# A change to a kernel

A Trainium2 kernel in Tile. Each change is traced through the code before it is run; then its result is given, and at the end why.

## The inputs

From the reference program:

~~~python
kernel_name = 'mk_gnn_preln_d1_gnn_r8_08bc4e'
_drawn_inputs = setup_inputs
def setup_inputs(seed: int=0):
    np.random.seed(seed)
    _w = jnp.asarray
    def _rec_inputs():
        import jax
        import jax.numpy as jnp
        _gk = jax.random.key(seed)
        x = -0.0003713 + 1 * jax.random.normal(jax.random.fold_in(_gk, 1), (12500, 128), jnp.float32)
        _s = jax.random.randint(jax.random.fold_in(_gk, 2), (200000,), 0, 12500, jnp.int32)
        _d = jax.random.randint(jax.random.fold_in(_gk, 3), (200000,), 0, 12500, jnp.int32)
        _loop = jnp.arange(12500, dtype=jnp.int32)
        src = jnp.concatenate([_s, _d, _loop])
        dst = jnp.concatenate([_d, _s, _loop])
        _o = jnp.argsort(dst, stable=True)
        src = src[_o]
        dst = dst[_o]
        edge_attr_48 = -4.21973e-05 + 0.999841 * jax.random.normal(jax.random.fold_in(_gk, 12), (412500, 48), jnp.float32)
        return (x, src, dst, edge_attr_48)
    x, src, dst, edge_attr_48 = _rec_inputs()
    def _L0_gnn_setup():
        import jax, jax.numpy as jnp
        import numpy as np
        N_NODES = 12500
        N_EDGES = 200000
        NODE_DIM = 128
        EDGE_DIM = 48
        GLOBAL_DIM = 64
        N_GRAPHS = 64
        HIDDEN = 256
        key = jax.random.key(seed)
        ks = jax.random.split(key, 9)
        nodes = jax.random.normal(ks[0], (N_NODES, NODE_DIM), dtype=jnp.float32)
        edges = jax.random.normal(ks[1], (N_EDGES, EDGE_DIM), dtype=jnp.float32)
        edge_index = jax.random.randint(ks[2], (2, N_EDGES), 0, N_NODES, dtype=jnp.int64)
        batch = jnp.sort(jax.random.randint(ks[3], (N_NODES,), 0, N_GRAPHS, dtype=jnp.int64))
        graph_globals = jax.random.normal(ks[4], (N_GRAPHS, GLOBAL_DIM), dtype=jnp.float32)
        in_dim = NODE_DIM + EDGE_DIM + GLOBAL_DIM
        s1 = 1.0 / np.sqrt(in_dim)
        s2 = 1.0 / np.sqrt(HIDDEN)
        W1 = jax.random.uniform(ks[5], (in_dim, HIDDEN), minval=-s1, maxval=s1, dtype=jnp.float32)
        b1 = jax.random.uniform(ks[6], (HIDDEN,), minval=-s1, maxval=s1, dtype=jnp.float32)
        W2 = jax.random.uniform(ks[7], (HIDDEN, NODE_DIM), minval=-s2, maxval=s2, dtype=jnp.float32)
        b2 = jax.random.uniform(ks[8], (NODE_DIM,), minval=-s2, maxval=s2, dtype=jnp.float32)
        return {'nodes': nodes, 'edges': edges, 'edge_index': edge_index, 'batch': batch, 'graph_globals': graph_globals, 'W1': W1, 'b1': b1, 'W2': W2, 'b2': b2}
    _L0_gnn_all = _L0_gnn_setup()
    _L0_gnn_in = {k: v for k, v in _L0_gnn_all.items() if k in ('graph_globals', 'W1', 'b1', 'W2', 'b2')}
    del _L0_gnn_all
    return {'x': x, 'src': src, 'dst': dst, 'edge_attr_48': edge_attr_48, 'L0_gnn_graph_globals': _L0_gnn_in['graph_globals'], 'L0_gnn_W1': _L0_gnn_in['W1'], 'L0_gnn_b1': _L0_gnn_in['b1'], 'L0_gnn_W2': _L0_gnn_in['W2'], 'L0_gnn_b2': _L0_gnn_in['b2']}
def setup_inputs(seed=0):
    import zlib
    import numpy as np
    out = dict(_drawn_inputs(seed))
    spreads = {}
    factors = {'L0_gnn_b1': 4.149}
    for name, (base, spread) in spreads.items():
        noise = np.random.default_rng([zlib.crc32(name.encode()), seed]).standard_normal(out[name].shape)
        drawn = base * np.exp(spread * noise) if base else spread * noise
        out[name] = jnp.asarray(drawn.astype(out[name].dtype))
    for name, factor in factors.items():
        out[name] = (out[name] * factor).astype(out[name].dtype)
    return out
~~~

## The kernel

This version passes the check below. Parts that the changes do not touch are left out, as marked.

~~~python
from contextlib import ExitStack
import concourse.bass as bass
import concourse.tile as tile
from concourse import mybir
from concourse.bass import ds
from concourse._compat import with_exitstack
F32 = mybir.dt.float32
I32 = mybir.dt.int32
AF = mybir.ActivationFunctionType
OP = mybir.AluOpType
AX = mybir.AxisListType
DVE = mybir.EngineType.DVE
LANDED = mybir.DependencyInfo(mybir.DependencyClass.Sync, mybir.DependencyReason.DATA)
PSUM = bass.MemoryType.PSUM
P = 128
EPS = 1e-5
@with_exitstack
def kernel_body(
# ... lines 19 to 21 left out
    dst: bass.AP,
# ... lines 23 to 29 left out
):
    nc = tc.nc
    N, D = x.shape
    E, DE = edge_attr.shape
    G = graph_globals.shape[1]
    H = W1.shape[1]
    NH = H // P
    HI = 64
    K2 = HI + DE
    T = 6
    CE = P * T
    W = 32
    CH = P // W
    CS = 2 * CH
    ES = CS * CE
    BEFORE, SECOND, WP = 118, 102, 116
    WG = SECOND + WP
    NCH = E // CE
    NSF = NCH // CS
    TAIL = E - NCH * CE
    NS = NSF + 1
    assert NCH == NSF * CS + 1 and TAIL % T == 0 and 0 < TAIL
    TP = TAIL // T
# ... lines 53 to 55 left out
    NSP = -(-NS // PER) * PER
    HALF = (2 * CH + 1) * CE * N // (2 * E)
    LAST = (2 * NCH - 1) * CE * N // (2 * E)
    SLACK = 47
    def centre(s):
        return SPAN * (s // PER) + EACH * (s % PER) + HALF if s < NSF else LAST
    def low(s):
        return max(0, min(N - 1, centre(s) - SLACK))
    def high(s):
        return max(0, min(N - 1, centre(s) + SLACK))
    blocks = []
    n0 = 0
    if N % (4 * P):
        assert N % (4 * P) % 2 == 0 and N % (4 * P) <= 2 * P
        blocks.append((0, N % (4 * P) // 2, 2))
        n0 = N % (4 * P)
    while n0 < N:
        r = 4 if N - n0 > 4 * P else 2
        blocks.append((n0, P, r))
        n0 += r * P
    NBL = len(blocks)
    ready = [max(s for s in range(NS) if low(s) - BEFORE < a + m * r) for a, m, r in blocks]
    parts = [(0, 4 * CS)]
    while parts[-1][0] + parts[-1][1] < NCH:
        c0 = parts[-1][0] + parts[-1][1]
        parts.append((c0, min(P, NCH - c0)))
    const = ctx.enter_context(tc.tile_pool(name="const", bufs=1))
    rel = const.tile([P, NCH, T], F32)
    relt = const.tile([P, T], F32)
    aggT = const.tile([HI + DE, N + WG], F32)
    at_i = const.tile([1, NSP], I32)
    bad = const.tile([1, 1], I32)
    ident = const.tile([P, P], F32)
    iota = const.tile([P, P], F32)
    ones = const.tile([P, P], F32)
    eps = const.tile([P, 1], F32)
    over = const.tile([P, 1], F32)
    overp = const.tile([P, 1], F32)
    w1h = const.tile([D, H], F32)
    w1a = const.tile([P, H], F32)
    w1u = const.tile([G, H], F32)
    w2 = const.tile([P, NH, D], F32)
    b1_sb = const.tile([P, NH], F32)
    u = const.tile([G, 1], F32)
    b2_sb = const.tile([P, D], F32)
    bias = const.tile([P, NH], F32)
    def load_edges(e, c, n):
        return nc.sync.dma_start(
            e[:, :n], edge_attr[c * CE:(c + n) * CE].rearrange("(c p t) d -> p c (t d)", p=P, t=T))
    def load_tail(e):
        nc.sync.dma_start(e[:TP], edge_attr[NCH * CE:E].rearrange("(p t) d -> p (t d)", t=T))
    def rows_of(ap, a, m, r):
        return ap[a:a + m * r].rearrange("(p r) d -> p (r d)", r=r)
    def by_rows(m):
        k = m - m % 16
        return [(0, k)] + ([(k, m)] if k < m else [])
    fast = ExitStack()
    with fast:
        ep = fast.enter_context(tc.tile_pool(name="edges", bufs=22))
        ohp = fast.enter_context(tc.tile_pool(name="oh", bufs=3))
        dp = fast.enter_context(tc.tile_pool(name="dst", bufs=2))
        xp = fast.enter_context(tc.tile_pool(name="x", bufs=5))
        mp = fast.enter_context(tc.tile_pool(name="mlp", bufs=2))
        ps_agg = fast.enter_context(tc.tile_pool(name="ps_agg", bufs=2, space=PSUM))
        ps_p = fast.enter_context(tc.tile_pool(name="ps_p", bufs=2, space=PSUM))
        ps_t = fast.enter_context(tc.tile_pool(name="ps_t", bufs=1, space=PSUM))
        ps_h = fast.enter_context(tc.tile_pool(name="ps_h", bufs=2, space=PSUM))
        ps_o = fast.enter_context(tc.tile_pool(name="ps_o", bufs=1, space=PSUM))
        one = fast.enter_context(tc.tile_pool(name="once", bufs=1))
        NCK = 4 * len(parts) + 2
        chk = one.tile([P, NCK + 1], F32)
        cen = one.tile([1, NSP], F32)
        dev = one.tile([1, NSP], F32)
        devc = one.tile([1, NSP], F32)
        pos = one.tile([P, NS, 2], F32)
        wcol = one.tile([P, 2], F32)
        wi = one.tile([P, 1], I32)
        perm = one.tile([P, CH, P // CH], F32)
        quarter = one.tile([P, CH], F32)
        same_c = one.tile([P, CH, W], F32)
        same_h = one.tile([P, P // CH], F32)
        NSB = 3
        sums = [one.tile([P, 2, P], F32, name=f"sums{i}") for i in range(NSB)]
        edges, onehots, places, banks_s, banks_p = ({} for _ in range(5))
        xs, scale, shift, xbs, ht, hids, pos_o, outs, banks, dsts = ({} for _ in range(10))
# ... lines 141 to 147 stand in the diff
            di = dsts[i]
            sub = dp.tile([P, 1], F32, name="sub")
            mid = dp.tile([P, 1], F32, name="mid")
            nc.vector.tensor_scalar(sub[:rows], di[:rows, CE // 2:CE // 2 + 1], float(-W // 2), None, OP.add)
            df = dp.tile([P, CE], F32, name="df")
            nc.vector.tensor_scalar(df[:rows], di[:rows], sub[:rows], None, OP.subtract)
            nc.vector.tensor_scalar(mid[:rows], sub[:rows], float(W // 2), None, OP.add)
            dsts[i] = df, mid
        def own_and_ref(i):
            n, rows = parts[i][1] // CS, parts[i][1]
            df, mid = dsts[i]
            a = dp.tile([P, P // CH], F32, name="own")
            nc.vector.tensor_scalar(a[:rows, :2 * n], same_h[:rows, :2 * n], mid[:rows], None, OP.mult)
            b = dp.tile([P, P // CS, 2], F32, name="ref")
            nc.vector.tensor_scalar(
                b[:rows, :n], perm[:rows, 0].rearrange("k (s h) -> k s h", h=2)[:, :n, 1:2].to_broadcast([rows, n, 2]),
                mid[:rows], -1.0, OP.mult, OP.mult)
            dsts[i] = df, mid, a, b
        def middles(i):
            c0, rows = parts[i]
            n = rows // CS
            s0 = c0 // CS
            _, mid, a, b = dsts[i]
            pt = ps_t.tile([P, 512], F32, name="pt")
            nc.tensor.matmul(pt[:, :2 * n], same_c[:rows].rearrange("k c w -> k (c w)"), a[:rows, :2 * n],
                             start=True, stop=False, skip_group_check=True)
            nc.tensor.matmul(pt[:, :2 * n], ones[:rows], b[:rows, :n].rearrange("k s h -> k (s h)"),
                             start=False, stop=True, skip_group_check=True)
            row = P
            nc.tensor.matmul(pt[0:1, row:row + n], mid[:rows],
                             perm[:rows, 0].rearrange("k (s h) -> k s h", h=2)[:, :n, 1], start=False, stop=True,
                             skip_group_check=True)
            m = n
            if i == len(parts) - 1:
                nc.tensor.matmul(pt[0:1, row + n:row + n + 1], mid[:rows], perm[:rows, 0, 2 * n:2 * n + 1],
                                 start=False, stop=True, skip_group_check=True)
                m = n + 1
            nc.vector.tensor_tensor(pos[:, s0:s0 + n], pt[:, :2 * n].rearrange("p (s h) -> p s h", h=2),
                                    wcol[:, None, :].to_broadcast([P, n, 2]), OP.add)
            r = slice(s0, s0 + m)
            mf = dp.tile([1, P], F32, name="mf")
            nc.vector.tensor_tensor(dev[:, r], pt[0:1, row:row + m], cen[:, r], OP.subtract)
            nc.vector.tensor_scalar(devc[:, r], dev[:, r], float(-SLACK), float(SLACK), OP.max, OP.min)
            nc.vector.tensor_tensor(mf[:, :m], devc[:, r], cen[:, r], OP.add)
            nc.vector.tensor_scalar(at_i[:, r], mf[:, :m], 0.0, float(N - 1), OP.max, OP.min)
        def spread_dst(i, h):
            c0, rows = parts[i]
            dv = dsts[i][0].rearrange("c (p t) -> c t p", t=T)
            pool, name = (ps_o, "po") if h and not i else (ps_t, "pt")
            pt = pool.tile([P, 512], F32, name=name)
            for t in range(3):
                nc.tensor.transpose(pt[:, t * rows:(t + 1) * rows], dv[:rows, 3 * h + t, :], ident[:rows, :rows])
            nc.scalar.copy(
                rel[:, c0:c0 + rows, 3 * h:3 * h + 3].rearrange("p c t -> p t c"),
                pt[:, :3 * rows].rearrange("p (t c) -> p t c", t=3))
        def outside(v, n, m, col, most=over):
            sc = mp.tile([P, CE], F32, name="sc")
            nc.scalar.activation(sc[:n, :m], v, AF.Relu, scale=-1.0, accum_out=chk[:n, col:col + 1])
            nc.scalar.activation(sc[:n, :m], v, AF.Relu, bias=most[:n], accum_out=chk[:n, col + 1:col + 2])
        def check_dst(i):
            c0, rows = parts[i]
            outside(dsts[i][0][:rows], rows, CE, 4 * i)
# ... lines 210 to 227 stand in the diff
                nc.vector.tensor_tensor(
                    oh[:k, a:b], iota[:k, None, :W].to_broadcast([k, b - a, W]),
                    r[:, :, None].to_broadcast([k, b - a, W]), OP.is_equal)
            def chunks(a, b):
                compare(P, a * T, b * T, rel[:, s * CS + a:s * CS + b, :].rearrange("p c t -> p (c t)"))
            if s == NSF:
                chunks(0, 1)
                compare(TP, T, 2 * T, relt[:TP])
            elif s < 2:
                chunks(0, CH)
                chunks(CH, CS)
# ... lines 239 to 257 stand in the diff
            to = sums[s % NSB].rearrange("p h (u f) -> p h u f", u=2)[:k, h, :, :DE]
            ps = banks_s.pop(s)
            nc.scalar.copy(to, ps[:k, h, None, :].to_broadcast([k, h.stop - h.start, 2, DE]))
        def place_columns(s):
            po = ohp.tile([P, 2, WP], F32, name="place")
            nc.vector.tensor_tensor(po, iota[:, None, :WP].to_broadcast([P, 2, WP]),
                                    pos[:, s, :, None].to_broadcast([P, 2, WP]), OP.is_equal)
            places[s] = po
        def place(s):
            banks_p[s] = pp = ps_p.tile([P, 512], F32, name="pp")
            po = places.pop(s)
            whole = s < NSF
            k = P if whole else 2 * W
            for h in range(2) if whole else (1,):
                nc.tensor.matmul(pp[:HI + DE, SECOND * h:SECOND * h + WP], sums[s % NSB][:k, h, :HI + DE], po[:k, h],
                                 start=(h == 0 or not whole), stop=(h == 1), skip_group_check=True)
        def add(s):
            _, v = nc.values_load_multi_w_load_instructions(
                at_i[0:1, s:s + 1], engines=[DVE], min_val=low(s), max_val=high(s),
                skip_runtime_bounds_check_because="clamped to these on the chip")
            a = 0 if s < NSF else SECOND
            to = aggT[:, ds(v[0] + a, WG - a)]
            nc.vector.tensor_tensor(to, to, banks_p.pop(s)[:HI + DE, a:WG], OP.add)
        def load_x(j):
            a, m, r = blocks[j]
# ... lines 283 to 289 stand in the diff
            st = mp.tile([P, 4, 6], F32, name="st")
            mv = mp.tile([P, 4, 2], F32, name="mv", bufs=3)
            for q in range(r):
                nc.vector.bn_stats(st[:m, q, :], xs[j][:m, q, :])
            for q in range(r):
                nc.vector.bn_aggr(mv[:m, q, :], st[:m, q, :])
            scale[j] = st, mv
        def root(j):
            a, m, r = blocks[j]
            st, mv = scale[j]
            sc = mp.tile([P, 4], F32, name="sc4", bufs=3)
            nc.scalar.activation(sc[:m, :r], mv[:m, :r, 1], AF.Sqrt, bias=eps[:m])
            scale[j] = sc, mv
        def factors(j):
            a, m, r = blocks[j]
            sc, mv = scale[j]
            sh = mp.tile([P, 4], F32, name="sh4", bufs=3)
            nc.vector.reciprocal(sc[:m, :r], sc[:m, :r])
            nc.vector.scalar_tensor_tensor(sh[:m, :r], mv[:m, :r, 0], -1.0, sc[:m, :r], OP.mult, OP.mult)
            scale[j], shift[j] = sc, sh
        def plus_b2(j):
            a, m, r = blocks[j]
            xb = mp.tile([P, 4, D], F32, name="xb", bufs=4)
            nc.gpsimd.tensor_tensor(xb[:m, :r], xs[j][:m, :r], b2_sb[:m, None, :].to_broadcast([m, r, D]), OP.add)
            xbs[j] = xb
        def normal(j):
            a, m, r = blocks[j]
            xn = mp.tile([P, 4, D], F32, name="xn")
            for q in range(r):
                nc.scalar.activation(xn[:m, q], xs[j][:m, q], AF.Relu,
                                     bias=shift[j][:m, q:q + 1], scale=scale[j][:m, q:q + 1])
            ht[j] = xn
        def turn(j):
            a, m, r = blocks[j]
            pt = ps_t.tile([P, 512], F32, name="pt")
            for q in range(r):
                nc.tensor.transpose(pt[:, q * m:(q + 1) * m], ht[j][:m, q], ident[:m, :m])
            ht[j] = pt
        def keep(j):
            a, m, r = blocks[j]
            hT = mp.tile([P, 4 * P], F32, name="hT")
            nc.scalar.copy(hT[:, :m * r].rearrange("d (p r) -> d r p", r=r),
                           ht[j][:, :m * r].rearrange("d (r p) -> d r p", r=r))
            ht[j] = hT
        def bank(j, h):
            n = blocks[j][1] * blocks[j][2]
            small = n <= 256
# ... lines 337 to 348 stand in the diff
            for q in range(0, n, 256):
                w = min(256, n - q)
                for h in range(NH):
                    c = BEFORE + a + q
                    k = slice(0, DE) if n <= 256 else slice(HI * h, HI * h + DE)
                    nc.tensor.matmul(hids[j, h][:, q:q + w], w1a[k, h * P:(h + 1) * P], aggT[k, c:c + w],
                                     start=False, stop=True, skip_group_check=True)
        def relu(j):
            a, m, r = blocks[j]
            hids[j] = mp.tile([P, NH, 4, P], F32, name="hid")
# ... lines 359 to 368 stand in the diff
            a, m, r = blocks[j]
            ot = mp.tile([P, 4, D], F32, name="ot", bufs=3)
            nc.vector.tensor_tensor(ot[:m, :r], pos_o[j][:m, :r], xbs[j][:m, :r], OP.add)
            outs[j] = ot
        def store(j):
            a, m, r = blocks[j]
            ov = outs[j].rearrange("p r d -> p (r d)")[:, :r * D]
            for p0, p1 in by_rows(m):
                nc.gpsimd.dma_start(rows_of(out, a + p0 * r, p1 - p0, r), ov[p0:p1])
        def load_weights():
            nc.gpsimd.dma_start(w1h, W1[0:D])
            nc.gpsimd.dma_start(w1a[0:DE], W1[D:D + DE])
            nc.gpsimd.dma_start(w1a[HI:K2], W1[D:D + DE])
            nc.gpsimd.dma_start(w1u, W1[D + DE:D + DE + G])
            with nc.allow_non_contiguous_dma(reason="a few hundred numbers, once"):
                nc.gpsimd.dma_start(b1_sb, b1.rearrange("(a p) -> p a", p=P))
                nc.gpsimd.dma_start(u, graph_globals[0:1].rearrange("a g -> g a"))
            nc.gpsimd.dma_start(w2, W2.rearrange("(a p) d -> p a d", p=P))
            nc.gpsimd.dma_start(b2_sb, b2[None, :].to_broadcast([P, D]))
        def bias_of_globals():
            pv = ps_o.tile([P, 512], F32, name="po")
            for h in range(NH):
                nc.tensor.matmul(pv[:, h:h + 1], w1u[:, h * P:(h + 1) * P], u, start=True, stop=True)
            nc.vector.tensor_tensor(bias, pv[:, :NH], b1_sb, OP.add)
        def deviation():
            nc.vector.tensor_tensor(dev[:, :NS], dev[:, :NS], devc[:, :NS], OP.subtract)
            nc.vector.tensor_tensor(devc[:, :NS], dev[:, :NS], dev[:, :NS], OP.mult)
            nc.vector.tensor_reduce(chk[0:1, NCK:NCK + 1], devc[:, :NS], AX.X, OP.max)
        tail_di = one.tile([P, T], I32)
        tail_md = one.tile([P, 1], I32)
        def load_tail_dst():
            ta = NCH * CE
            at = ta - CE // 2
            with nc.allow_non_contiguous_dma(reason="84 numbers, once"):
                nc.sync.dma_start(tail_di[:TP], dst[ta:E].rearrange("(p t) -> p t", t=T))
                nc.sync.dma_start(tail_md[:TP], dst[None, at:at + 1].to_broadcast([TP, 1]))
        def tail_dst():
            sub = one.tile([P, 1], F32)
            nc.vector.tensor_scalar(sub[:TP], tail_md[:TP], float(-W // 4), None, OP.add)
            nc.vector.tensor_scalar(relt[:TP], tail_di[:TP], sub[:TP], None, OP.subtract)
# ... lines 409 to 417 stand in the diff
        AHEAD = 5
        EARLY = 2
        FLIGHT = 5
        LAG = 2
        with tc.manual_schedule():
            load_dst(0)
            nc.vector.memset(ident, 0.0)
            nc.vector.memset(perm, 0.0)
            nc.vector.memset(ones, 1.0)
            nc.gpsimd.affine_select(out=ident, in_=ident, compare_op=OP.not_equal, fill=1.0, base=0,
                                    pattern=[[-1, P]], channel_multiplier=1)
            nc.gpsimd.iota(iota, pattern=[[1, P]], base=0, channel_multiplier=0,
                           allow_small_or_imprecise_dtypes=True)
            nc.gpsimd.affine_select(out=perm, in_=perm, compare_op=OP.not_equal, fill=1.0, base=0,
                                    pattern=[[-1, CH], [-CH, P // CH]], channel_multiplier=1)
            nc.gpsimd.iota(wi, pattern=[[0, 1]], base=0, channel_multiplier=1)
            nc.gpsimd.iota(cen, pattern=[[SPAN, NSP // PER], [EACH, PER]], base=HALF, channel_multiplier=0,
                           allow_small_or_imprecise_dtypes=True)
            nc.gpsimd.memset(cen[:, NSF:NS], float(LAST))
            ZN = 16
            zw = -(-aggT.shape[1] // ZN)
            def zero(i):
                nc.gpsimd.memset(aggT[:, i * zw:min((i + 1) * zw, aggT.shape[1])], 0.0)
            zero(0)
            nc.vector.memset(eps, EPS)
            nc.vector.memset(over, float(1 - W))
            nc.vector.memset(overp, float(1 - WP))
            nc.vector.memset(chk, 0.0)
            for t in sums:
                nc.vector.memset(t, 0.0)
            warm = one.tile([P, 1], F32)
            nc.scalar.activation(warm, eps, AF.Sqrt, bias=eps)
# ... lines 450 to 463 stand in the diff
            nc.vector.tensor_reduce(same_h, perm.rearrange("k c a -> k a c"), AX.X, OP.add)
            nc.vector.tensor_single_scalar(wi, wi, W - 1, OP.bitwise_and)
            nc.vector.tensor_scalar(wcol[:, 0:1], wi, float(SECOND), None, OP.add)
            nc.vector.tensor_copy(wcol[:, 1:2], wi)
# ... lines 468 to 540 stand in the diff
        WA = HI
        BA = 100
        assert N % BA == 0
        with tc.tile_pool(name="any", bufs=1) as ap, tc.tile_pool(
            name="ps_any", bufs=1, space=PSUM
        ) as pp:
            lo_row = ap.tile([1, NCH + 1], I32, name="lo_row")
            hi_row = ap.tile([1, NCH + 1], I32, name="hi_row")
            nc.gpsimd.memset(aggT, 0.0)
            def limits(df, rows, c0):
                sp = ap.tile([P, 2], F32, name="sp")
                nc.vector.tensor_reduce(sp[:rows, 0:1], df, AX.X, OP.min)
                nc.vector.tensor_reduce(sp[:rows, 1:2], df, AX.X, OP.max)
                nc.vector.tensor_scalar(sp[:rows], sp[:rows], 0.0, float(N - 1), OP.max, OP.min)
                for s, row in ((0, lo_row), (1, hi_row)):
                    pr = pp.tile([1, P], F32, name="pr")
                    nc.tensor.transpose(pr[:, :rows], sp[:rows, s:s + 1], ident[:rows, :rows])
                    nc.vector.tensor_copy(row[:, c0:c0 + rows], pr[:, :rows])
                return sp
            for c0 in range(0, NCH, P):
                rows = min(P, NCH - c0)
                di = ap.tile([P, CE], I32, name="di2")
                nc.sync.dma_start(di[:rows], dst[c0 * CE:(c0 + rows) * CE].rearrange("(c e) -> c e", e=CE))
                df = ap.tile([P, CE], F32, name="df2")
                nc.vector.tensor_copy(df[:rows], di[:rows])
                sp = limits(df[:rows], rows, c0)
                nc.vector.tensor_scalar(df[:rows], df[:rows], sp[:rows, 0:1], None, OP.subtract)
                dv = df.rearrange("c (p t) -> c t p", t=T)
                for t in range(T):
                    pt = pp.tile([P, P], F32, name="pt2")
                    nc.tensor.transpose(pt[:, :rows], dv[:rows, t, :], ident[:rows, :rows])
                    nc.scalar.copy(rel[:, c0:c0 + rows, t], pt[:, :rows])
            ta = NCH * CE
            d1 = ap.tile([1, TAIL], I32, name="d1")
            nc.sync.dma_start(d1, dst[None, ta:E])
            f1 = ap.tile([1, TAIL], F32, name="f1")
            nc.vector.tensor_copy(f1, d1)
            sp = limits(f1, 1, NCH)
            nc.vector.tensor_scalar(f1, f1, sp[0:1, 0:1], None, OP.subtract)
            for t in range(T):
                pt = pp.tile([P, P], F32, name="pt2")
                nc.tensor.transpose(pt[:TP, :1], f1.rearrange("c (p t) -> c t p", t=T)[:, t, :], ident[:1, :1])
                nc.scalar.copy(relt[:TP, t:t + 1], pt[:TP, :1])
            def windows(e, r_view, c, k):
                lo, hi = [nc.values_load(row[0:1, c], min_val=0, max_val=N - 1,
                                         skip_runtime_bounds_check_because="clamped to 0..N-1 on the chip")
                          for row in (lo_row, hi_row)]
                r = ap.tile([P, T], F32, name="r")
                nc.vector.tensor_scalar(r[:k], r_view, float(WA), None, OP.add)
                with tc.For_i(lo, hi + 1, WA) as at:
                    at = nc.s_assert_within(at, 0, N - 1, skip_runtime_bounds_check_because="at most hi")
                    nc.vector.tensor_scalar(r[:k], r[:k], float(-WA), None, OP.add)
                    oh = ap.tile([P, T, WA], F32, name="oh2")
                    nc.vector.tensor_tensor(oh[:k], iota[:k, None, :WA].to_broadcast([k, T, WA]),
                                            r[:k, :, None].to_broadcast([k, T, WA]), OP.is_equal)
                    ps = pp.tile([DE, WA], F32, name="ps2")
                    for t in range(T):
                        nc.tensor.matmul(ps, e[:k, t * DE:(t + 1) * DE], oh[:k, t, :],
                                         start=(t == 0), stop=(t == T - 1))
                    to = aggT[:DE, ds(at + BEFORE, WA)]
                    nc.vector.tensor_tensor(to, to, ps, OP.add)
            with tc.For_i(0, NCH, 1) as c:
                e = ap.tile([P, T * DE], F32, name="e2")
                nc.sync.dma_start(e, edge_attr[ds(c * CE, CE)].rearrange("(p t) d -> p (t d)", t=T))
                windows(e, rel[:, ds(c, 1), :].rearrange("p c t -> p (c t)"), ds(c, 1), P)
            e = ap.tile([P, T * DE], F32, name="e3")
            load_tail(e)
            windows(e, relt[:TP], slice(NCH, NCH + 1), TP)
            with tc.For_i(0, N, BA) as a:
# ... lines 610 to 627 left out
                nc.vector.tensor_copy(ag[:DE], aggT[:DE, ds(a + BEFORE, BA)])
                hid = ap.tile([P, NH, BA], F32, name="hid2")
                for h in range(NH):
                    ph = pp.tile([P, BA], F32, name="ph2")
                    nc.tensor.matmul(ph, w1h[:, h * P:(h + 1) * P], hT, start=True, stop=False)
                    nc.tensor.matmul(ph, w1a[:DE, h * P:(h + 1) * P], ag[:DE], start=False, stop=True)
                    nc.scalar.activation(hid[:, h], ph, AF.Relu, bias=bias[:, h:h + 1])
                po = pp.tile([P, D], F32, name="po2")
                for h in range(NH):
                    nc.tensor.matmul(po[:BA], hid[:, h], w2[:, h], start=(h == 0), stop=(h == NH - 1))
                ot = ap.tile([P, D], F32, name="ot2")
                nc.vector.tensor_tensor(ot[:BA], po[:BA], xt[:BA], OP.add)
                nc.vector.tensor_tensor(ot[:BA], ot[:BA], b2_sb[:BA], OP.add)
                nc.sync.dma_start(out[ds(a, BA)], ot[:BA])
_INS = ["x", "dst", "edge_attr_48", "L0_gnn_graph_globals", "L0_gnn_W1", "L0_gnn_b1", "L0_gnn_W2", "L0_gnn_b2"]
_OUTS = [((12500, 128), "float32")]
def kernel(**inputs):
# ... lines 645 to 651 left out
    for name in _INS:
        a = _np.ascontiguousarray(inputs[name])
        arrays[f"in_{name}_dram"] = a
        args.append(nc.dram_tensor(f"in_{name}_dram", a.shape, _mybir.dt.from_np(a.dtype), kind="ExternalInput").ap())
    for i, (shape, dtype) in enumerate(_OUTS):
        dt = _mybir.dt.from_np(_np.dtype(dtype))
        args.append(nc.dram_tensor(f"out_{i}_dram", shape, dt, kind="ExternalOutput").ap())
# ... lines 659 to 663 left out
~~~

## The check

Each version is built for the chip and then run in the instruction-level simulator with its race detector on. The run must end, and the outputs must be finite and agree with the reference within bounds. A version can fail by a data race, a semaphore race, a deadlock, NaN or inf, wrong values, a read of memory that it has not written, or a refusal by the build. The simulator fills memory that was never written with NaN and refuses most reads of bytes that still belong to an earlier tile. Tile gives a tile its slot at its first write; tiles of one tag take their slots in the order in which the code first writes them, while other ready work may be reordered; a deadlock over slots is found when the kernel is built.

## Change 1, to the kernel above

~~~diff
--- before.py
+++ after.py
@@ -141,7 +141,9 @@
         def load_dst(i):
             c0, rows = parts[i]
             di = dp.tile([P, CE], I32, name="di")
-            nc.sync.dma_start(di[:rows], dst[c0 * CE:(c0 + rows) * CE].rearrange("(c e) -> c e", e=CE))
+            now = nc.sync.dma_start(di[:rows], dst[c0 * CE:(c0 + rows) * CE].rearrange("(c e) -> c e", e=CE))
+            if i > 1:
+                few(now)
             dsts[i] = di
         def shift_dst(i):
             c0, rows = parts[i]
@@ -210,18 +212,18 @@
             n, s0 = rows // CS, c0 // CS
             outside(pos[:, s0:s0 + n].rearrange("p s h -> p (s h)"), P, 2 * n, 4 * i + 2, overp)
         flight = []
-        def load(s):
-            es = []
-            for c in range(0, CS if s < NSF else 2, 2):
+        def few(now):
+            if len(flight) == FLIGHT:
+                tc.add_manual_dep(now.ins, flight.pop(0).ins.name, LANDED, reason="few loads under way")
+            flight.append(now)
+        def load(s, h):
+            for c in range(CH * h, CH * (h + 1), 2) if s < NSF else range(2 * h, 2, 2):
                 e = ep.tile([P, 2, T * DE], F32, name="e")
                 now = load_edges(e, s * CS + c, 2 if s < NSF else 1)
                 if s == NSF:
                     load_tail(e[:, 1])
-                if len(flight) == FLIGHT:
-                    tc.add_manual_dep(now.ins, flight.pop(0).ins.name, LANDED, reason="few loads under way")
-                flight.append(now)
-                es += [e[:, 0], e[:, 1]]
-            edges[s] = es
+                few(now)
+                edges.setdefault(s, []).extend([e[:, 0], e[:, 1]])
         def onehot(s):
             oh = ohp.tile([P, CS * T, W], F32, name="oh")
             def compare(k, a, b, r):
@@ -239,19 +241,20 @@
             else:
                 chunks(0, CS)
             onehots[s] = oh
-        def aggregate(s):
-            es, oh = edges.pop(s), onehots.pop(s)
-            ps = ps_agg.tile([P, 512], F32, name="ps")[:, :2 * DE].rearrange("p (h f) -> p h f", h=2)
-            banks_s[s] = ps
+        def aggregate(s, h):
             whole = s < NSF
-            for h in range(2) if whole else (1,):
-                for t in range(T):
-                    for q in range(CH) if whole else range(2):
-                        c = CH * h + q if whole else q
-                        k = P if whole or not q else TP
-                        nc.tensor.matmul(
-                            ps[W * q:W * (q + 1), h], oh[:k, c * T + t], es[c][:k, t * DE:(t + 1) * DE],
-                            start=(t == 0 and (h == 0 or not whole)), stop=(t == T - 1), skip_group_check=True)
+            if h == 0:
+                banks_s[s] = ps_agg.tile([P, 512], F32, name="ps")[:, :2 * DE].rearrange("p (h f) -> p h f", h=2)
+                if not whole:
+                    return
+            ps, es, oh = banks_s[s], edges[s], onehots[s]
+            for t in range(T):
+                for q in range(CH) if whole else range(2):
+                    c = CH * h + q if whole else q
+                    k = P if whole or not q else TP
+                    nc.tensor.matmul(
+                        ps[W * q:W * (q + 1), h], oh[:k, c * T + t], es[c][:k, t * DE:(t + 1) * DE],
+                        start=(t == 0 and (h == 0 or not whole)), stop=(t == T - 1), skip_group_check=True)
         def keep_sums(s):
             h = slice(0, 2) if s < NSF else slice(1, 2)
             k = P if s < NSF else 2 * W
@@ -283,7 +286,9 @@
             xt = xp.tile([P, 4, D], F32, name="xt")
             xv = xt.rearrange("p r d -> p (r d)")[:, :r * D]
             for p0, p1 in by_rows(m):
-                nc.sync.dma_start(xv[p0:p1], rows_of(x, a + p0 * r, p1 - p0, r))
+                now = nc.sync.dma_start(xv[p0:p1], rows_of(x, a + p0 * r, p1 - p0, r))
+            if j > 1:
+                few(now)
             xs[j] = xt
         def stats(j):
             a, m, r = blocks[j]
@@ -337,12 +342,11 @@
             if h == 0 or not small:
                 banks[j] = ps_h.tile([P, 512], F32, name="ph")
             return n, small, banks[j][:, 256 * h * small:256 * h * small + n]
-        def first_h(j):
-            for h in range(NH):
-                n, small, ph = bank(j, h)
-                nc.tensor.matmul(ph, w1h[:, h * P:(h + 1) * P], ht[j][:, :n], start=(h == 0 or not small),
-                                 stop=False, skip_group_check=True)
-                hids[j, h] = ph
+        def first_h(j, h):
+            n, small, ph = bank(j, h)
+            nc.tensor.matmul(ph, w1h[:, h * P:(h + 1) * P], ht[j][:, :n], start=(h == 0 or not small),
+                             stop=False, skip_group_check=True)
+            hids[j, h] = ph
         def first_a(j):
             a, m, r = blocks[j]
             n = m * r
@@ -359,10 +363,11 @@
             for h in range(NH):
                 nc.scalar.activation(hids[j][:, h, :r, :m], hids.pop((j, h)).rearrange("h (p r) -> h r p", r=r),
                                      AF.Relu, bias=bias[:, h:h + 1])
-        def second(j):
-            a, m, r = blocks[j]
-            pos_o[j] = ps_o.tile([P, 512], F32, name="po").rearrange("p (r d) -> p r d", r=4)
-            for q in range(r):
+        def second(j, q0):
+            a, m, r = blocks[j]
+            if q0 == 0:
+                pos_o[j] = ps_o.tile([P, 512], F32, name="po").rearrange("p (r d) -> p r d", r=4)
+            for q in range(q0, q0 + 2):
                 for h in range(NH):
                     nc.tensor.matmul(pos_o[j][:m, q], hids[j][:, h, q, :m], w2[:, h], start=(h == 0), stop=(h == NH - 1))
         def result(j):
@@ -409,9 +414,10 @@
             outside(relt[:TP], TP, T, 4 * len(parts))
             nc.vector.tensor_copy(pos[:, NSF], wcol[:, 1:2].to_broadcast([P, 2]))
             nc.vector.tensor_scalar(pos[W:2 * W, NSF], pos[W:2 * W, NSF], float(W // 4), None, OP.add)
+        worst = one.tile([P, 1], F32)
+        def worst_of_all():
+            nc.vector.tensor_reduce(worst, chk, AX.X, OP.max)
         def verdict():
-            worst = one.tile([P, 1], F32)
-            nc.vector.tensor_reduce(worst, chk, AX.X, OP.max)
             pv = ps_t.tile([P, 512], F32, name="pt")
             nc.tensor.matmul(pv[0:1, :1], worst, ones[:, 0:1], start=True, stop=True)
             nc.vector.tensor_scalar(bad, pv[0:1, :1], 0.0, 1.0, OP.max, OP.min)
@@ -450,14 +456,18 @@
             shift_dst(0)
             spread_dst(0, 0)
             spread_dst(0, 1)
-            load(0)
+            load(0, 0)
+            load(0, 1)
             load_dst(1)
             load_x(0)
-            load(1)
-            load(2)
+            load(1, 0)
+            load(1, 1)
+            load(2, 0)
+            load(2, 1)
             load_x(1)
             for s in range(3, AHEAD):
-                load(s)
+                load(s, 0)
+                load(s, 1)
             onehot(0)
             nc.vector.tensor_reduce(quarter, perm, AX.X, OP.add)
             nc.vector.tensor_copy(same_c, quarter[:, :, None].to_broadcast([P, CH, W]))
@@ -468,73 +478,127 @@
             onehot(1)
             load_weights()
             todo = {}
-            def at(s, f, *a):
-                todo.setdefault(s, []).append((f, a))
-            start = [r + LAG + 1 for r in ready]
-            start[0] += 1
-            at(start[0] - 1, bias_of_globals)
+            def at(k, f, *a):
+                todo.setdefault(max(0, k), []).append((f, a))
+            SHARE = 1.05
+            NW = NBL - 2
+            where, room = {}, {}
+            def piece(name, j, k, us, *fs):
+                k = max(k, piece.last)
+                while room.setdefault(k, SHARE + min(0.0, room.get(k - 1, 0.0))) < us / 2:
+                    k += 1
+                room[k] -= us
+                piece.last = where[name, j] = k
+                for f, a in fs:
+                    at(k, f, *a)
+            piece.last = 0
+            def turned(j):
+                k = 2 if j < 2 else 2 * (ready[j] + LAG + 1) - 4
+                piece("turn", j, k, 0.16 * blocks[j][2], (turn, (j,)), (keep, (j,)))
+            def hidden_x(j):
+                us = 0.22 * blocks[j][2]
+                piece("h0", j, where["turn", j] + 2, us, (first_h, (j, 0)))
+                piece("h1", j, where["h0", j], us, (first_h, (j, 1)))
+            turned(0)
+            hidden_x(0)
+            for j in range(NW):
+                r = blocks[j][2]
+                piece("a", j, 2 * (ready[j] + LAG + 1) + (2 if j == 0 else 0), 0.27 * r, (first_a, (j,)), (relu, (j,)))
+                if j + 1 < NW:
+                    turned(j + 1)
+                for q in range(0, r, 2):
+                    piece("o", j, where["a", j] + 2, 0.9, (second, (j, q)))
+                if j + 1 < NW:
+                    hidden_x(j + 1)
+                at(where["o", j] + 1, result, j)
+                at(where["o", j] + 1, store, j)
+            for j in range(NBL):
+                k = where["turn", j] if j < NW else 2 * NS - 4 + 2 * (j - NW)
+                where["turn", j] = k
+                if j > 1:
+                    at(k - 20, load_x, j)
+                near = j < 2
+                at(k - (6 if near else 8), stats, j)
+                at(k - (4 if near else 6), root, j)
+                at(k - 4, factors, j)
+                at(k - 4, plus_b2, j)
+                at(k - 2, normal, j)
+            at(where["a", 0] - 2, bias_of_globals)
+            taken = {where["turn", j] for j in range(NBL)}
+            def apart(k, f, *a):
+                while k - 1 in taken or k in taken or k + 1 in taken:
+                    k -= 1
+                taken.add(k)
+                at(k, f, *a)
+                return k
             at(0, own_and_ref, 0)
             at(1, middles, 0)
-            at(1, check_dst, 0)
-            for i in range(1, len(parts)):
-                need = parts[i][0] // CS
-                if i > 1:
-                    at(need - 12, load_dst, i)
-                at(max(0, need - 6), shift_dst, i)
-                at(max(0, need - 5), own_and_ref, i)
-                at(need - 4 if i > 1 else 1, spread_dst, i, 0)
-                at(need - 3 if i > 1 else 2, spread_dst, i, 1)
-                at(need - 2 if i > 1 else 3, middles, i)
-                at(need - 1 if i > 1 else 4, check_dst, i)
-            at(NS - 4, deviation)
-            at(NS - 40, load_tail_dst)
-            at(NS - 20, tail_dst)
-            at(NS - 3, verdict)
+            at(2, check_dst, 0)
+            at(0, shift_dst, 1)
+            at(1, own_and_ref, 1)
+            at(2, spread_dst, 1, 0)
+            at(3, spread_dst, 1, 1)
+            at(5, middles, 1)
+            at(6, check_dst, 1)
+            for i in range(2, len(parts)):
+                need = 2 * (parts[i][0] // CS)
+                k = apart(need - 4, middles, i)
+                at(k + 2, check_dst, i)
+                k = apart(k - 1, spread_dst, i, 1)
+                k = apart(k - 1, spread_dst, i, 0)
+                at(k - 2, own_and_ref, i)
+                at(k - 4, shift_dst, i)
+                at(k - 16, load_dst, i)
+            at(2 * (NS - 40), load_tail_dst)
+            at(2 * (NS - 20), tail_dst)
+            at(2 * (NS - 10), deviation)
+            at(2 * (NS - 9), worst_of_all)
+            apart(2 * (NS - 7), verdict)
             for i in range(1, ZN):
-                at(max(0, min(s for s in range(NS) if high(s) + WG > i * zw) - 2), zero, i)
-            for j in range(NBL):
-                s = start[j]
-                last = NBL - j if j >= NBL - 2 else 0
-                if last:
-                    s = start[NBL - 3] + 3 - last
-                if j < 2:
-                    before = {stats: 4, root: 3, factors: 3, plus_b2: 3, normal: 2, turn: 1, keep: 1, first_h: 0}
-                else:
-                    before = {load_x: 12, stats: 6, root: 5, factors: 4, plus_b2: 4, normal: 3, turn: 2, keep: 2,
-                              first_h: 1}
-                for f, n in before.items():
-                    if not (last and f in (turn, keep, first_h)):
-                        at(max(0, s - n), f, j)
-                if not last:
-                    at(s, first_a, j)
-                    at(s, relu, j)
-                    at(s + 1, second, j)
-                    at(s + 2, result, j)
-                    at(s + 2, store, j)
-            x1, x2, h = NBL - 2, NBL - 1, NS + LAG
-            for s, f, j in ((h - 3, turn, x1), (h - 3, keep, x1), (h - 3, turn, x2), (h - 3, keep, x2),
-                            (h - 2, first_h, x1), (h - 2, first_h, x2),
-                            (h - 1, first_a, x1), (h - 1, relu, x1), (h, first_a, x2), (h, relu, x2),
-                            (h, second, x1), (h, result, x1), (h, store, x1),
-                            (h, second, x2), (h, result, x2), (h, store, x2)):
-                at(s, f, j)
-            for s in range(max(todo) + 1):
-                if 0 <= s - LAG < NS:
-                    place(s - LAG)
-                    add(s - LAG)
-                if AHEAD <= s + AHEAD - 1 < NS:
-                    load(s + AHEAD - 1)
-                for f, a in todo.get(s, []):
-                    f(*a)
-                if s < NS:
-                    aggregate(s)
-                    keep_sums(s)
-                if s == 1:
-                    place_columns(0)
-                if 0 < s < NS:
-                    place_columns(s)
-                if s + EARLY < NS:
-                    onehot(s + EARLY)
+                at(2 * (min(s for s in range(NS) if high(s) + WG > i * zw) - 2), zero, i)
+            x1, x2 = NBL - 2, NBL - 1
+            for j in (x1, x2):
+                at(where["turn", j], turn, j)
+                at(where["turn", j], keep, j)
+            for s in range(NS):
+                for h in range(2):
+                    k = 2 * s + h
+                    if h == 0 and s >= LAG:
+                        place(s - LAG)
+                    if s + AHEAD - 1 >= AHEAD and s + AHEAD - 1 < NS:
+                        load(s + AHEAD - 1, h)
+                    if h == 1 and s >= LAG:
+                        add(s - LAG)
+                    for f, a in todo.pop(k, []):
+                        f(*a)
+                    aggregate(s, h)
+                    if h == 0 and s + EARLY < NS:
+                        onehot(s + EARLY)
+                    if h == 1:
+                        keep_sums(s)
+                        if s == 1:
+                            place_columns(0)
+                        if s > 0:
+                            place_columns(s)
+            rest = [f for k in sorted(todo) for f in todo.pop(k)]
+            place(NS - 2)
+            add(NS - 2)
+            first_h(x1, 0)
+            first_h(x1, 1)
+            place(NS - 1)
+            add(NS - 1)
+            first_h(x2, 0)
+            first_h(x2, 1)
+            first_a(x1)
+            relu(x1)
+            for f, a in rest:
+                f(*a)
+            first_a(x2)
+            relu(x2)
+            for j in (x1, x2):
+                second(j, 0)
+                result(j)
+                store(j)
     isbad = nc.values_load(bad[0:1, 0:1], min_val=0, max_val=1,
                            skip_runtime_bounds_check_because="clamped to 0..1 on the chip")
     with tc.If(isbad >= 1):
~~~

### Trace

**1. The diff, hunk by hunk.**
- `load_dst`: parts above 1 enter `few`, a bound on loads in flight (`dp` tag `di`).
- `load(s, h)`: edge loads in halves (`ep`, 22 slots); `edges` is extended per half.
- `aggregate(s, h)`: matmuls in halves; one `ps_agg` bank per s; `edges` and `onehots` are no longer popped.
- `load_x`: blocks above 1 enter `few` (`xp`, 5 slots).
- `first_h(j, h)` and `second(j, q0)`: split (`ps_h` 2 banks, `ps_o` 1).
- `worst_of_all`: split from `verdict` (`worst`, `chk`).
- Prologue: split calls only.
- Main schedule: steps k = 2s+h, placed by `piece` with `SHARE`; leftovers go into `rest`, run inside a new tail.

**2. Constants.** NCH = 537, NSF = 67, NS = 68, TAIL = 84, TP = 14. N % 512 = 212, so the blocks are (0,106,2), then 23 with r = 4, then two with r = 2. NBL = 26, NW = 24, x1 = 24, x2 = 25. The main loop covers k = 0..135.

**3. Edge loads.** For s < 67, h gives c = 0,2 and then 4,6: four tiles. For s = 67, `range(2*h, 2, 2)` gives one tile at h = 0 and none at h = 1; `load_tail(e[:, 1])` fills the other half. At k = 2s+1 the live tiles are s to s+4, at most 20 of 22. The waits that `few` adds point only to earlier loads, so they form no cycle by themselves.

**4. Aggregation halves.** Does the split spoil accumulation? `start` stays on t = 0 of h = 0, one per quadrant q. The h = 1 columns find their bits clear and overwrite first. The Trainium skill states this for flag-less matmuls after `first_mm` in the same bank and quadrant. `ps_agg` is its own bank, so turns or middles in between do not touch it. For s = 67 the h = 0 call only names the tile, and `start` comes at h = 1. `keep_sums` follows h = 1. This closes.

**5. One-hots, places, sums.** `onehot(s+2)` now comes at k = 2s; its slot of 3 belonged to s-1, last read at 2s-1. `place(s)` is at 2s+4 and `keep_sums(s+3)` at 2s+7, so `sums` is safe. `onehot(4)` at k = 4 follows `spread_dst(1,1)` at 3. For later parts, `apart(need - 4, middles, i)` and the two spreads fall no later than the one-hot at need-4.

**6. Check values.** `deviation` is at 116, `worst_of_all` at 118, and `verdict` starts from 122 and moves back only while a neighbour is in `taken`. This depends on the turns, computed next.

**7. Running `piece` by hand.** For r = 4 the costs are: turn 0.64, each h 0.88, a 1.08, each o 0.9. A step begins with 1.05, plus only a negative carry; `min(0.0, ...)` discards anything left over.
- Turn 0 is at 2, and h0/h1 of block 0 are at 4. With ready[0] near 1, a0 is at 10 (room 0.51). Turn 1 is at 10 too (0.51 ≥ 0.32, room -0.13). o0 is at 12 (room 0.15).
- h0 of block 1: 0.15 < 0.44, so 13 (room 0.17). h1: 0.17 < 0.44, so 14. a1: 0.17 < 0.54, so 15, leaving -0.03.
- Turn 2: -0.03 < 0.32, so 16. The two o pieces of block 1 go to 17 and 18, since 0.15 < 0.45. h0 and h1 of block 2 go to 19 and 20, a2 to 21.

**8. The period.** From then on each r = 4 block takes six steps: a, turn, o, o, h, h, with no two able to share a step. Data for a block arrive every 512 nodes, about 2.75 super-chunks or 5.5 steps, so `ready` cannot set a slower pace and the plan falls behind. a(j) = 9 + 6j: a21 = 135, h0/h1 of block 22 = 139/140, a22 = 141, a23 = 147. The lines defining `EACH` and `SPAN` are left out, but the period does not need them: even ready[0] = 0 moves everything only two steps earlier, and later `ready` values can only delay.

**9. Verdict revisited.** Turn(j) = 4 + 6j from j = 1, so turns 19, 20 and 21 are at 118, 124 and 130. 122 has neighbours 121 and 123, both free, so `verdict` stays at 122, after 118. That closes step 6.

**10. What ends in `rest`.** Everything at k ≥ 136: turn 22 (136), second(21) (137, 138), first_h(22) (139, 140), first_a(22)/relu(22) (141), turn 23, and so on through block 23. The tail, however, runs `first_h(x1, ...)`, `first_h(x2, ...)`, `first_a(x1)`, `relu(x1)`, then `for f, a in rest: f(*a)`, then `first_a(x2)`, `relu(x2)`.

**11. PSUM slots of `ph`.** Do two banks carry this order? relu(21) at 135 frees both. x1 is small (n = 256) and takes one bank for both halves; x2 takes the other. `relu(x1)` frees one. In `rest`, `first_h(22, 0)` takes it. `first_h(22, 1)` calls `bank` again, since n = 512 is not small, and needs x2's bank. That bank is released only after `relu(x2)`, which reads it. `relu(x2)` needs `first_a(x2)`, which stands after all of `rest`. In code order on TensorE, `first_h(22, 1)` blocks the matmul that would free its slot.

**12. Could reordering rescue it?** The `hid` tag (`mlp`, 2 slots) is first written in code order 21, x1, 22, 23, x2. `relu(x2)` writes its `hid` after those of 22 and 23. The h = 1 part of `relu(22)` needs `first_h(22, 1)`, so hid 22 cannot be finished, nor released by `second(22, ...)`, until x2's `ph` bank is free. x2's `hid` needs that slot of 22. The cycle stays even if `first_a(x2)` moves ahead.

**13. Remaining slots, briefly.** `xt`: load_x(24) at 112 reuses block 17 (normal at 104), and load_x(22) at 116 follows normal(19), appended earlier at 116. `hT`: keep(25) at 134 follows first_h(21,1), earlier in the same list. `ps_t` tiles are each read right after their writes. None of these fails earlier.

**14. Weighing.** Nothing found gives a race or wrong values. The slot cycle over `ph` and `hid` follows from static placement and does not depend on timing. A deadlock over slots, found when the kernel is built, is the forecast.

Verdict before the run: it deadlocks (chance of passing: 5 in 100).

### Result

The version deadlocked.

~~~text
DeadlockException: Deadlock detected!
Tile ph_6330 (needed by I-6331, InstMatmult from kernel.py::347) is waiting for a slot of tag 'ph' (without tag= or offset=, a tile's tag is its name) of pool 'ps_h' (bufs=2); all of that tag's slots are held by ph_6294, ph_6325.
If the tiles on a line above must be live at the same time, raise bufs= for their tag or give some of them another tag.
  line 723, in kernel: with _tile.TileContext(nc) as tc:
~~~

## Trying a fix

Step 11 found this fault. Held `ph_6294` is the bank of x2 and held `ph_6325` that of `first_h(22, 0)` in `rest`; `ph_6330`, wanted by I-6331 at line 347, is `first_h(22, 1)`. Blocks 22 and 23 must finish before x1 and x2 take `hT` or `ph` slots.

~~~diff
--- before.py
+++ after.py
@@ -514,5 +514,5 @@
                 at(where["o", j] + 1, store, j)
             for j in range(NBL):
-                k = where["turn", j] if j < NW else 2 * NS - 4 + 2 * (j - NW)
+                k = where["turn", j] if j < NW else max(2 * NS - 4, where["h1", NW - 1]) + 2 * (j - NW)
                 where["turn", j] = k
                 if j > 1:
@@ -584,4 +584,6 @@
             place(NS - 2)
             add(NS - 2)
+            for f, a in rest:
+                f(*a)
             first_h(x1, 0)
             first_h(x1, 1)
@@ -592,6 +594,4 @@
             first_a(x1)
             relu(x1)
-            for f, a in rest:
-                f(*a)
             first_a(x2)
             relu(x2)
~~~

`rest` now finishes blocks 22 and 23 first, so x1 and x2 find both `ph` banks and `hid` slots free. Moving `rest` alone would strand `keep(22)` on the `hT` of x1; the turns of x1 and x2 therefore move to 146 and 148, behind `first_h(23, 1)`. By count `xn`, `xb`, `sc4` and `xt` also fit. Left over is a race or wrong value that the build stop hid, which looks less likely than a pass. Chance of passing: 82 in 100.

The patched version passed the check.

The build and check now pass, so the order with `rest` ahead of x1 and x2 closes the slot cycle; the patched version was not run on a chip. It cures the fault. Neither hunk was tested alone. "must finish" is too strong: `keep(x1)` stands at 146, `first_a(23)` at 147. Given up is the preparation of x1 and x2 inside the main loop, all but `load_x`, which stands at 126 and 128. `min(0.0, ...)` in `piece` is another place to mend.

## Why change 1 failed

A PSUM slot is free only after its tile's last reader, here `relu`, so while both slots are taken, work that needs a new bank may not hold back the work that this reader waits for. Here `first_h(22, 1)` stands ahead of `first_a(x2)` on TensorE, and `relu(x2)` waits for `first_a(x2)`. This comes from the pool's `bufs=2` and from the order that `manual_schedule` keeps.

Before the change, `start` was taken from `ready` alone, with no budget. Every wide block passed its `relu` before `first_h(x1)` at NS + LAG - 2, so no wide block still needed a `ph` bank once x1 took one.

On a chip. The build stops while the instructions are being ordered, so no program exists and nothing reaches a chip.

The trace in hindsight. Steps 7, 8 and 11 decided it, and they hold: a0 is at 10, a1 at 15, a2 at 21, then a period of six. In step 7 ready[0] was only assumed near 1; with about 186 nodes per super-chunk it comes to 1, although the lines defining `EACH` and `SPAN` are left out. In the patched version `hid` is now first written in the order 21, 22, 23, x1, x2, and `second(23, ...)` stands in `rest`, ahead of `relu(x1)` and `relu(x2)`.

To carry over. When a change places pipeline pieces by a computed budget and runs the leftovers inside a hand-written tail, run the budget to the last block and check that no leftover needs a PSUM slot whose release waits for work held back by that leftover.
